# A change to a kernel

A Trainium2 kernel in Tile for eight cores. Each change is traced through the code before it is run; then its result is given, and at the end why.

## The inputs

From the reference program:

~~~python
kernel_name = 'mk_adj_resnorm_d2_adj_r2_9e34f1'
~~~

The reference program's inputs, by name, type and shape, before any split over the cores:

~~~text
x: bfloat16 [4096, 256]
adj: bfloat16 [4096, 4096]
L0_gnn_Wks: bfloat16 [8, 256, 64]
L0_gnn_Wqs: bfloat16 [8, 256, 64]
L0_gnn_Wvs: bfloat16 [8, 256, 64]
L0_gnn_Wo: bfloat16 [8, 64, 256]
L1_gnn_W_neigh: bfloat16 [256, 256]
L1_gnn_b_neigh: bfloat16 [256]
L1_gnn_W_self: bfloat16 [256, 256]
L1_gnn_b_self: bfloat16 [256]
~~~

## The kernel

This version passes the check below.

~~~python
import ml_dtypes
import numpy as np
import concourse.bass as bass
from concourse import mybir
A = mybir.AluOpType
F = mybir.ActivationFunctionType
X = mybir.AxisListType.X
BF = mybir.dt.bfloat16
F32 = mybir.dt.float32
F16 = mybir.dt.float16
U32 = mybir.dt.uint32
TA, TB = 4, 8
P = 128
NI = 4
NH = 8
NT = 32
BIG = 1.0e16
OFF = -1.0e4
CAP = 50.0
LO, HI = 1.0e-25, 1.0e20
def input_shard_spec():
    return {}
def ap_of(t, offset, pattern):
    return bass.AP(t.tensor if hasattr(t, "tensor") else t, offset, pattern)
def kernel(tc, ins, outs):
    nc = tc.nc
    x, adj = ins["x"], ins["adj"]
    Wk, Wq, Wv, Wo = (ins["L0_gnn_" + n] for n in ("Wks", "Wqs", "Wvs", "Wo"))
    Wn, bn = ins["L1_gnn_W_neigh"], ins["L1_gnn_b_neigh"]
    Ws, bs = ins["L1_gnn_W_self"], ins["L1_gnn_b_self"]
    out = outs[0]
    pid = nc.sync.partition_id()
    bfn = ml_dtypes.bfloat16
    cb = np.zeros((P, 5 * P + 2), np.float32)
    cb[:, 0:P] = np.eye(P)
    kk, mm = np.meshgrid(np.arange(P), np.arange(P), indexing="ij")
    cb[:, P:2 * P] = np.where(kk < mm, 0.0, -1.0)
    cb[:, 2 * P:3 * P] = (np.arange(P) - P)[None, :]
    cb[:, 3 * P:4 * P] = np.eye(P)
    cb[:64, 4 * P] = 1.0
    cb[64:, 4 * P + 1] = 1.0
    cb[:, 4 * P + 2:] = 1.0
    cb_d = nc.inline_tensor(cb.astype(bfn), name="cb_c")
    cf = np.zeros((P, 3 * 64), np.float32)
    cf[:, 0:32] = (np.arange(32) % TA != 0)[None, :]
    cf[:, 32:64] = (np.arange(32) % TB != 0)[None, :]
    cf[:, 64:P] = np.concatenate([np.eye(64), np.eye(64)], 0)
    cf[:, P:] = (cf[:, 64:P] - 1) * -OFF
    cf_d = nc.inline_tensor(cf, name="cf_c")
    nid_d = nc.inline_tensor(np.tile(np.arange(8, dtype=np.float32)[:, None, None], (1, P, 1)), name="nid_c")
    xr = x[:, :].rearrange("(p i c) d -> c p i d", i=NI, c=8)
    adr = adj[:, :].rearrange("(p i c) m -> c p i m", i=NI, c=8)
    from contextlib import ExitStack
    with ExitStack() as es:
        cp = es.enter_context(tc.sbuf_pool(name="consts", bufs=1))
        wp = es.enter_context(tc.sbuf_pool(name="work", bufs=2))
        inner = es.enter_context(ExitStack())
        pp = es.enter_context(tc.psum_pool(name="ps", bufs=2))
        adjp = inner.enter_context(tc.sbuf_pool(name="adjp", bufs=1))
        ohp = inner.enter_context(tc.sbuf_pool(name="ohp", bufs=4))
        ep = inner.enter_context(tc.sbuf_pool(name="ep", bufs=4))
        boff = cp.tile([P, 1], F32, name="boff")
        nc.vector.memset(boff[:], OFF)
        b01 = cp.tile([P, 1], F32, name="b01")
        nc.vector.memset(b01[:], 0.01)
        mh5 = cp.tile([P, 1], F32, name="mh5")
        nc.vector.memset(mh5[:], -0.5)
        maskT = cp.tile([P, NI, 12, 64], BF, name="maskT")
        warm = maskT[:, 0].rearrange("p u q -> p (u q)")[:, 0:512]
        nc.vector.memset(warm, 0.0)
        tab = cp.tile([P, 1], F32, name="tab")
        nc.scalar.activation(tab[:], b01[:], F.Exp)
        aT = cp.tile([P, NI, 32, 129], F16, name="aT")
        ids = cp.tile([P, 32], F32, name="ids")
        nc.gpsimd.iota(ids[:], pattern=[[1, 32]], base=-2048, channel_multiplier=32, allow_small_or_imprecise_dtypes=True)
        for i in range(NI):
            nc.gpsimd.tensor_copy(aT[:, i, :, 64], ids[:])
        xg = cp.tile([P, NI, 12, 256], BF, name="xg")
        def heat(n):
            for k in range(n):
                pw = pp.tile([P, 512], F32, name="pw", tag="z%d" % (k % 3), bufs=1)
                nc.tensor.matmul(pw[:], lhsT=warm[:, 0:P], rhs=warm, start=True, stop=True)
        heat(12)
        ao = [adjp.tile([P, 4096], BF, name="ao", bufs=4) for i in range(NI)]
        xo = cp.tile([P, NI, 256], BF, name="xo")
        wq = cp.tile([P, 2, NH, 64], BF, name="wq")
        wk = cp.tile([P, 2, NH, 64], BF, name="wk")
        wv = cp.tile([P, 2, NH, 64], BF, name="wv")
        cbt = cp.tile([P, 5 * P + 2], BF, name="cbt")
        nc.scalar.dma_start(out=cbt[:], in_=cb_d[:, :])
        def load_w(t, w):
            for a in range(2):
                nc.sync.dma_start(out=t[:, a], in_=w[:, a * P:(a + 1) * P, :].rearrange("h p k -> p h k"))
        def load_a(i):
            nc.sync.dma_start(out=ao[i][:], in_=adr[bass.ds(pid, 1), :, i, :].rearrange("c p m -> (c p) m"))
        load_a(0)
        nc.sync.dma_start(out=xo[:], in_=xr[bass.ds(pid, 1)].rearrange("c p i d -> (c p) i d"))
        load_w(wq, Wq)
        load_w(wk, Wk)
        cft = cp.tile([P, 3 * 64], F32, name="cft")
        nc.sync.dma_start(out=cft[:], in_=cf_d[:, :])
        dg16 = cp.tile([P, NI], BF, name="dg16")
        for i in range(NI):
            nc.sync.dma_start(out=dg16[:, i:i + 1], in_=bass.AP(adj, pid * 4097 + i * 8 * 4097, [[32 * 4097, P], [1, 1]]))
        load_a(1)
        load_w(wv, Wv)
        load_a(2)
        wo = cp.tile([P, 4, 256], BF, name="wo")
        nc.sync.dma_start(out=wo[:], in_=Wo[:, :, :].rearrange("(b t) k o -> (t k) b o", t=2))
        wn = cp.tile([P, 2, 256], BF, name="wn")
        ws = cp.tile([P, 2, 256], BF, name="ws")
        nc.sync.dma_start(out=wn[:], in_=Wn[:, :].rearrange("(a p) d -> p a d", p=P))
        nc.sync.dma_start(out=ws[:], in_=Ws[:, :].rearrange("(a p) d -> p a d", p=P))
        brow = cp.tile([P, 2, 256], BF, name="brow")
        nc.sync.dma_start(out=brow[0:1, 0, :], in_=bn[None, :])
        nc.sync.dma_start(out=brow[0:1, 1, :], in_=bs[None, :])
        load_a(3)
        ident, rankm, iom = cbt[:, 0:P], cbt[:, P:2 * P], cbt[:, 2 * P:3 * P]
        idsel, ones = cbt[:, 3 * P:4 * P + 2], cbt[:, 4 * P + 2:]
        def copy(k, dst, src):
            (nc.scalar.copy if k else nc.vector.tensor_copy)(dst, src)
        ring = [0]
        def bank(shape, dt, wide=True):
            tags = ("m", "z0", "sc", "m", "z1", "pk", "m", "z2") if wide else ("m",)
            ring[0] += 1
            tag = tags[ring[0] % len(tags)]
            return pp.tile(shape, dt, name="bk", tag=tag, bufs=3 if tag == "m" else 1)
        def transposes(dst, srcs, k=0, wide=True):
            for j, (d, ss) in enumerate(zip(dst, srcs)):
                pt = bank([P, len(ss), P], BF, wide)
                for e, s1 in enumerate(ss):
                    nc.tensor.transpose(pt[:, e, :], s1, ident)
                copy((j + k) % 2, d, pt[:])
        wkT = cp.tile([P, 4, 256], BF, name="wkT")
        xoT = cp.tile([P, 2, NI, P], BF, name="xoT")
        qT = cp.tile([P, 4, 512], BF, name="qT")
        qps = {}
        def head_blocks(w):
            return [[w[:, a, 2 * b:2 * b + 2, :].rearrange("p h k -> p (h k)") for a in range(2)] for b in range(4)]
        def prep_q():
            transposes([wkT[:, b].rearrange("p (a d) -> p a d", a=2) for b in range(4)], head_blocks(wk))
            transposes([xoT[:, a] for a in range(2)], [[xo[:, i, a * P:(a + 1) * P] for i in range(NI)] for a in range(2)])
            for b in range(4):
                pm = bank([P, 512], F32)
                for a in range(2):
                    nc.tensor.matmul(pm[:], lhsT=wq[:, a, 2 * b:2 * b + 2, :].rearrange("p h k -> p (h k)"),
                                     rhs=xoT[:, a].rearrange("p i q -> p (i q)"), start=(a == 0), stop=(a == 1))
                (nc.scalar.mul if b % 2 else nc.vector.tensor_scalar_mul)(qT[:, b, :], pm[:], 0.125)
        def prep_qp(i, wide=False):
            qps[i] = ep.tile([P, 2, 2, NH, 64], BF, name="qp", bufs=2)
            for a in range(2):
                pm = [bank([P, 4, P], F32, wide) for f in range(2)]
                for b in range(4):
                    for f in range(2):
                        r = slice(64 * f, 64 * f + 64)
                        nc.tensor.matmul(pm[f][:, b, :], lhsT=wkT[r, b, a * P:(a + 1) * P], rhs=qT[r, b, i * P:(i + 1) * P], start=True, stop=True)
                for f in range(2):
                    copy(f if wide else 0, qps[i][:, a, :, f::2, :].rearrange("p g h q -> p h g q"), pm[f][:].rearrange("p h (g q) -> p h g q", g=2))
                yield
        idx = cp.tile([P, NI, 12], U32, name="idx")
        over = cp.tile([P, NI], F32, name="over")
        selfm = cp.tile([P, NI, 64], F32, name="selfm")
        slots = cp.tile([P, NI, 64], BF, name="slots")
        io8 = cp.tile([P, P, 8], BF, name="io8")
        nc.vector.tensor_copy(io8[:], iom.unsqueeze(2).to_broadcast([P, P, 8]))
        def lists_t(i, wide=False):
            v = ao[i][:].rearrange("p (m t) -> p t m", t=32)
            pres = wp.tile([P, 2, 32], BF, name="pres")
            for j, t0 in enumerate(range(0, 32, 3)):
                n = min(3, 32 - t0)
                pt = bank([P, 3, 130], F32, wide)
                for e in range(n):
                    nc.tensor.matmul(pt[:, e], lhsT=v[:, t0 + e, :], rhs=idsel, start=True, stop=True)
                nc.vector.tensor_scalar_min(pres[:, :, t0:t0 + n].rearrange("p g t -> p t g"), pt[:, 0:n, P:P + 2], 1.0)
                o = bass.AP(aT[:].tensor, aT[:, i, t0, 0].offset, [list(aT[:].ap[0]), [129, n], [65, 2], [1, 64]])
                copy(j % (2 if wide else 4) != 1, o, pt[:, 0:n, 0:P].rearrange("p t (g q) -> p t g q", g=2))
                yield
            incl = wp.tile([P, 64], BF, name="incl")
            pf = pres[:].rearrange("p g t -> p (g t)")
            nc.vector.tensor_tensor_scan(incl[:], cft[:, 0:64], pf, 0.0, op0=A.mult, op1=A.add)
            ps = pp.tile([P, 512], F32, name="ps", tag="m", bufs=3)
            nc.tensor.matmul(ps[:, 0:64], lhsT=rankm, rhs=pf, start=True, stop=False)
            nc.tensor.matmul(ps[:, 0:64], lhsT=ones, rhs=incl[:], start=False, stop=True)
            nc.vector.scalar_tensor_tensor(slots[:, i, :], pf, -128.0, ps[:, 0:64], op0=A.mult, op1=A.add)
            ov = wp.tile([P, 64], F32, name="ov")
            nc.vector.tensor_tensor_reduce(ov[:], ps[:, 0:64], pf, 1.0, 0.0, op0=A.mult, op1=A.max, accum_out=over[:, i:i + 1])
            sw = wp.tile([P, 1], F32, name="sw")
            nc.vector.tensor_scalar_mul(sw[:], dg16[:, i:i + 1], float(np.log1p(-np.exp(-0.01))))
            nc.vector.scalar_tensor_tensor(selfm[:, i, :], cft[:, 64:P], sw[:], cft[:, P:], op0=A.mult, op1=A.add)
            yield
        def lists_u(i):
          for us in ([0, 1], [2, 3], [4, 5], [6, 7], [8, 9], [10, 11]) if i == 0 else ([0, 1, 2, 3], [4, 5, 6, 7], [8, 9, 10, 11]):
            pk = pp.tile([P, 4, 65], F32, name="pk", tag="pk", bufs=1)
            inA = us[0] < 8
            for e, u in enumerate(us):
                ts = [u * TA + k for k in range(TA)] if inA else [(u - 8) * TB + k for k in range(TB)]
                if not inA or e % 2 == 0:
                    oh = ohp.tile([P, P, 8], BF, name="oh")
                    col = ts[0] if inA else 32 + ts[0]
                    nc.vector.tensor_tensor(oh[:], io8[:], slots[:, i, col:col + 8].unsqueeze(1).to_broadcast([P, P, 8]), op=A.is_equal)
                for k, t in enumerate(ts):
                    nc.tensor.matmul(pk[:, e, :], lhsT=oh[:, :, t % 8], rhs=aT[:, i, t, 0:65] if inA else aT[:, i, t, 64:129],
                                     start=(k == 0), stop=(k == len(ts) - 1))
                    yield
            (m0, i0), n = (0, 64) if inA else (1, 0), len(us)
            nc.vector.tensor_scalar_add(idx[:, i, us[0]:us[0] + n], pk[:, 0:n, i0], 2048.0)
            nc.scalar.activation(maskT[:, i, us[0]:us[0] + n, :], pk[:, 0:n, m0:m0 + 64], F.Identity, bias=boff[:], scale=-OFF)
            for u in us:
                nc.gpsimd.indirect_dma_start(out=xg[:, i, u, :256], out_offset=None, in_=x[:, :],
                                             in_offset=bass.IndirectOffsetOnAxis(ap=idx[:, i, u:u + 1], axis=0))
        zTs = {}
        lsum = cp.tile([P, NI, 2, 4], F32, name="lsum")
        def bc(m):
            return m.unsqueeze(1).to_broadcast([P, NH, 64])
        pselfs, zs, xts, lastexp = {}, {}, {}, [None]
        def qrhs(a, i, g):
            return qps[i][:, a, g].rearrange("p h q -> p (h q)")
        def capped_exp(e1, sc, m, **kw):
            e0 = ep.tile([P, NH, 64], F32, name="e0", bufs=3)
            nc.vector.scalar_tensor_tensor(e0[:], sc[:].rearrange("p (h q) -> p h q", h=NH), CAP, bc(m), op0=A.min, op1=A.add)
            return nc.scalar.activation(e1[:], e0[:], F.Exp, **kw)
        def attn_self(i):
            sc = pp.tile([P, 512], F32, name="sc", tag="sc", bufs=1)
            for a in range(2):
                for g in range(2):
                    r = slice(64 * g, 64 * g + 64)
                    nc.tensor.matmul(sc[r, :], lhsT=xoT[:, a, i, r], rhs=qrhs(a, i, g), start=(a == 0), stop=(a == 1))
            pselfs[i] = ep.tile([P, NH, 64], BF, name="pself", bufs=2)
            capped_exp(pselfs[i], sc, selfm[:, i, :], bias=b01[:])
        def fetch(i, u):
            pt = pp.tile([P, 2, P], BF, name="ptx", tag="m", bufs=3)
            for a in range(2):
                nc.tensor.transpose(pt[:, a, :], xg[:, i, u, a * P:(a + 1) * P], ident)
            xts[i, u] = ep.tile([P, 2, P], BF, name="xt")
            nc.scalar.copy(xts[i, u][:], pt[:])
        def zacc(z, lhs, rhs, start, stop, r=slice(0, P)):
            for b in range(4):
                w = lhs[:, 2 * b:2 * b + 2, :].rearrange("p h q -> p (h q)")
                nc.tensor.matmul(z[b // 2][:, b % 2, :], lhsT=w, rhs=rhs, start=start and b % 2 == 0, stop=stop and b % 2 == 1)
                nc.tensor.matmul(z[2][:, b:b + 1], lhsT=w, rhs=ones[r, 0:1], start=start and b == 0, stop=stop and b == 3)
        def attn_u(i, u):
            g = 0 if u < 8 else 1
            xt = xts.pop((i, u))
            sc = pp.tile([P, 512], F32, name="sc", tag="sc", bufs=1)
            for a in range(2):
                nc.tensor.matmul(sc[:], lhsT=xt[:, a, :], rhs=qrhs(a, i, g), start=(a == 0), stop=(a == 1))
            e1 = ep.tile([P, NH, 64], BF, name="e1")
            lastexp[0] = capped_exp(e1, sc, maskT[:, i, u, :])
            return e1
        def attn_z(i, u, e1):
            g = 0 if u < 8 else 1
            if u in (0, 8):
                zs[i, g] = [pp.tile([P, 2, 256] if b < 2 else [P, 4], F32, name="z%d" % b, tag="z%d" % b, bufs=1) for b in range(3)]
                r = slice(64 * g, 64 * g + 64)
                zacc(zs[i, g], pselfs[i][r], xo[r, i, :], True, False, r)
            zacc(zs[i, g], e1, xg[:, i, u, :256], False, u in (7, 11))
            if u in (7, 11):
                finish_z(i, g)
        def finish_z(i, g):
            z = zs.pop((i, g))
            rl = wp.tile([P, 4], F32, name="rl")
            zn = ep.tile([P, 4, 256], BF, name="zn", bufs=2)
            nc.vector.tensor_scalar_max(lsum[:, i, g, :], z[2][:], 1.0e-30)
            nc.vector.reciprocal(rl[:], lsum[:, i, g, :])
            for b in range(4):
                (nc.vector.tensor_scalar_mul if b % 2 else nc.scalar.mul)(zn[:, b, :], z[b // 2][:, b % 2, :], rl[:, b:b + 1])
            r = slice(64 * g, 64 * g + 64)
            if g == 0:
                zTs[i] = ep.tile([P, 2, NH, P], BF, name="zT", bufs=2)
            for a in range(2):
                pt = pp.tile([P, 4, P], BF, name="pt", tag="m", bufs=3)
                for b in range(4):
                    nc.tensor.transpose(pt[:, b, :], zn[:, b, a * P:(a + 1) * P], ident)
                copy(a, zTs[i][:, a, :, r], pt[:].rearrange("p b (h q) -> p (b h) q", h=2))
        wnT = cp.tile([P, 2, 256], BF, name="wnT")
        wsT = cp.tile([P, 2, 256], BF, name="wsT")
        def prep_n():
            for t, w in ((wnT, wn), (wsT, ws)):
                transposes([t[:, a].rearrange("p (o d) -> p o d", o=2) for a in range(2)],
                           [[w[:, o, a * P:(a + 1) * P] for o in range(2)] for a in range(2)], wide=False)
        rdeg = cp.tile([P, NI], F32, name="rdeg")
        dsum = cp.tile([P, NI, 4], F32, name="dsum")
        def degree(i, k, behind):
            with tc.issue_after(behind.ins):
                nc.scalar.activation(ao[i][:, 1024 * k:1024 * k + 1024], ao[i][:, 1024 * k:1024 * k + 1024], F.Copy, accum_out=dsum[:, i, k:k + 1])
            if k == 3:
                nc.vector.tensor_reduce(rdeg[:, i:i + 1], dsum[:, i, :], axis=X, op=A.add)
                nc.vector.tensor_scalar_add(rdeg[:, i:i + 1], rdeg[:, i:i + 1], 1e-5)
                nc.vector.reciprocal(rdeg[:, i:i + 1], rdeg[:, i:i + 1])
        def layernorm(dst, src, dst2=None):
            st = wp.tile([P, 6], F32, name="st")
            nc.vector.bn_stats(st[:], src)
            mv = wp.tile([P, 2], F32, name="mv")
            nc.vector.bn_aggr(mv[:], st[:])
            ve = wp.tile([P, 1], F32, name="ve")
            nc.vector.tensor_scalar_add(ve[:], mv[:, 1:2], 1e-5)
            rs = wp.tile([P, 1], F32, name="rs")
            nc.gpsimd.tensor_tensor(rs[:], ve[:], mh5[:], op=A.pow)
            nc.vector.tensor_scalar(dst, src, mv[:, 0:1], rs[:], op0=A.subtract, op1=A.mult)
            if dst2 is not None:
                nc.vector.tensor_scalar(dst2, src, mv[:, 0:1], rs[:], op0=A.subtract, op1=A.mult)
        mine = cp.tile([P, NI, 256], BF, name="mine")
        x1f = cp.tile([P, NI, 256], F32, name="x1f")
        every = cp.tile([P, NI, 8, 256], BF, name="every")
        wslf = cp.tile([P, NI, 256], F32, name="wslf")
        x1T = cp.tile([P, 2, NI, P], BF, name="x1T")
        def epilogue(i, pool):
            zT = zTs.pop(i)
            po = pp.tile([P, 4, P], F32, name="po", tag="m", bufs=3)
            for b in range(4):
                for a in range(2):
                    for h in range(2):
                        nc.tensor.matmul(po[64 * h:64 * h + 64, b, :], lhsT=wv[:, a, 2 * b + h, :], rhs=zT[:, a, 2 * b + h, :], start=(a == 0), stop=(a == 1))
            oT = pool.tile([P, 4, P], BF, name="oT", bufs=2)
            nc.scalar.copy(oT[:], po[:])
            pm = pp.tile([P, 512], F32, name="pm", tag="m", bufs=3)
            for b in range(4):
                nc.tensor.matmul(pm[:, :256], lhsT=oT[:, b, :], rhs=wo[:, b, :], start=(b == 0), stop=(b == 3))
            r1 = wp.tile([P, 256], F32, name="r1")
            nc.vector.tensor_tensor(r1[:], pm[:, :256], xo[:, i, :], op=A.add)
            layernorm(mine[:, i, :], r1[:], x1f[:, i, :])
        def self_part(i):
            transposes([x1T[:, :, i, :]], [[mine[:, i, a * P:(a + 1) * P] for a in range(2)]], wide=False)
            pn = pp.tile([P, 512], F32, name="pn", tag="m", bufs=3)
            for a in range(2):
                nc.tensor.matmul(pn[:, :256], lhsT=x1T[:, a, i, :], rhs=wsT[:, a, :], start=(a == 0), stop=False)
            for k in range(2):
                nc.tensor.matmul(pn[:, :256], lhsT=ones[0:1, :], rhs=brow[0:1, k, :], start=False, stop=(k == 1))
            nc.scalar.copy(wslf[:, i, :], pn[:, :256])
        def dense(fb):
            xa = every[:].rearrange("p i c d -> p (i c) d")
            nc.sync.dma_start(out=xa, in_=x[:, :].rearrange("(t p) d -> p t d", p=P))
            xT = fb.tile([P, 2, 4096], BF, name="xT")
            for t in range(0, NT, 2):
                transposes([xT[:, a, t * P:(t + 2) * P].rearrange("p (t q) -> p t q", t=2) for a in range(2)],
                           [[xa[:, t + e, a * P:(a + 1) * P] for e in range(2)] for a in range(2)], wide=False)
            row = fb.tile([P, 1], F32, name="row")
            iot = fb.tile([P, 512], F32, name="iot")
            nc.gpsimd.iota(iot[:], pattern=[[1, 512]], base=0, channel_multiplier=-32, allow_small_or_imprecise_dtypes=True)
            nc.sync.dma_start(out=row[:], in_=nid_d[bass.ds(pid, 1)].rearrange("c p o -> (c p) o"))
            for i in range(NI):
                bias = fb.tile([P, 4096], BF, name="bias")
                nc.sync.dma_start(out=bias[:], in_=adr[bass.ds(pid, 1), :, i, :].rearrange("c p m -> (c p) m"))
                for n in range(8):
                    b = bias[:, n * 512:(n + 1) * 512]
                    eye = fb.tile([P, 512], F32, name="eye")
                    nc.vector.tensor_scalar(eye[:], iot[:], float(n * 512 - 8 * i), row[:], op0=A.add, op1=A.is_equal)
                    nc.vector.tensor_tensor(b, b, eye[:], op=A.max)
                    nc.vector.tensor_scalar(b, b, 1.0, BIG, op0=A.subtract, op1=A.mult)
                    nc.vector.scalar_tensor_tensor(b, eye[:], 0.01, b, op0=A.mult, op1=A.add)
                zTs[i] = fb.tile([P, 2, NH, P], BF, name="zTd")
                for h in range(NH):
                    r = slice(64 * (h % 2), 64 * (h % 2) + 64)
                    qh = fb.tile([P, 2, P], BF, name="qh")
                    for a in range(2):
                        pm = bank([P, 512], F32, wide=False)
                        nc.tensor.matmul(pm[:, 0:P], lhsT=wkT[r, h // 2, a * P:(a + 1) * P], rhs=qT[r, h // 2, i * P:(i + 1) * P], start=True, stop=True)
                        nc.vector.tensor_copy(qh[:, a, :], pm[:, 0:P])
                    sc = fb.tile([P, 4096], F32, name="scd")
                    for n in range(8):
                        pm = bank([P, 512], F32, wide=False)
                        for a in range(2):
                            nc.tensor.matmul(pm[:], lhsT=qh[:, a, :], rhs=xT[:, a, n * 512:(n + 1) * 512], start=(a == 0), stop=(a == 1))
                        nc.vector.tensor_tensor(sc[:, n * 512:(n + 1) * 512], pm[:], bias[:, n * 512:(n + 1) * 512], op=A.add)
                    nm = fb.tile([P, 1], F32, name="nm")
                    nc.vector.tensor_reduce(nm[:], sc[:], axis=X, op=A.max, negate=True)
                    pr = fb.tile([P, 4096], BF, name="pr")
                    l = fb.tile([P, 1], F32, name="l")
                    nc.scalar.activation(pr[:], sc[:], F.Exp, bias=nm[:], accum_out=l[:])
                    rl = fb.tile([P, 1], F32, name="rld")
                    nc.vector.reciprocal(rl[:], l[:])
                    nc.vector.tensor_scalar_mul(pr[:], pr[:], rl[:])
                    pz = [pp.tile([P, 512], F32, name="pzd", tag="z%d" % a, bufs=1) for a in range(2)]
                    for t in range(0, NT, 4):
                        prT = fb.tile([P, 4, P], BF, name="prT")
                        transposes([prT[:]], [[pr[:, (t + e) * P:(t + e + 1) * P] for e in range(4)]], wide=False)
                        for e in range(4):
                            for a in range(2):
                                nc.tensor.matmul(pz[a][:, :P], lhsT=xa[:, t + e, a * P:(a + 1) * P], rhs=prT[:, e, :], start=(t + e == 0), stop=(t + e == NT - 1))
                    for a in range(2):
                        copy(a, zTs[i][:, a, h, :], pz[a][:, :P])
                epilogue(i, fb)
                self_part(i)
            with tc.collective(replica_groups=[list(range(8))], shared_outs=[every[:]], sems=NI) as cc:
                for i in range(NI):
                    cc.remote_dma_broadcast_einops(every[:, i], mine[:, i, :], remote_sem=cc.sems[i], repeat="R p f -> S p R f")
                    cc.wait_inc(cc.sems[i], 16, acquire=[every[:, i]])
        def pull(gen, n):
            for _ in range(n):
                if next(gen, "end") == "end":
                    return
        pull(lists_t(0, wide=True), 99)
        g0 = lists_u(0)
        pull(g0, 8)
        prep_q()
        pull(prep_qp(0, wide=True), 99)
        pull(g0, 99)
        steps = [(i, u) for i in range(NI) for u in range(12)]
        for (i, u) in steps[:3]:
            fetch(i, u)
        ok = cp.tile([P, 2], BF, name="ok")
        oks = cp.tile([P, 8, 2], BF, name="oks")
        flag = cp.tile([P, 1], U32, name="flag")
        def verdict(cc):
            lf = lsum[:].rearrange("p i g b -> p (i g b)")
            v = wp.tile([P, 36], F32, name="v", bufs=1)
            nc.vector.tensor_scalar(v[:, 0:32], lf, LO, None, op0=A.is_ge)
            nc.vector.scalar_tensor_tensor(v[:, 0:32], lf, HI, v[:, 0:32], op0=A.is_le, op1=A.mult)
            nc.vector.tensor_scalar(v[:, 32:36], over[:], 127.5, None, op0=A.is_le)
            nc.vector.tensor_reduce(ok[:, 0:1], v[:], axis=X, op=A.min)
            nc.vector.tensor_copy(ok[:, 1:2], ok[:, 0:1])
            cc.remote_dma_broadcast_einops(oks[:], ok[:], remote_sem=cc.sems[NI], repeat="R p f -> S p R f")
            cc.wait_inc(cc.sems[NI], 16, acquire=[oks[:]])
        with tc.collective(replica_groups=[list(range(8))], shared_outs=[every[:], oks[:]], sems=NI + 1) as cc:
            def send(i):
                cc.remote_dma_broadcast_einops(every[:, i], mine[:, i, :], remote_sem=cc.sems[i], repeat="R p f -> S p R f")
                cc.wait_inc(cc.sems[i], 16, acquire=[every[:, i]])
            e1s = {}
            for k, (i, u) in enumerate(steps):
                if u == 0:
                    more = i + 1 < NI
                    gt, gu, gq = (lists_t(i + 1), lists_u(i + 1), prep_qp(i + 1)) if more else [iter(())] * 3
                    attn_self(i)
                if k + 3 < len(steps):
                    fetch(*steps[k + 3])
                e1s[k] = attn_u(i, u)
                if k > 1:
                    attn_z(*steps[k - 2], e1s.pop(k - 2))
                if u < 3:
                    pull(gt, 4)
                else:
                    pull(gu, 8)
                if 6 <= u < 8:
                    pull(gq, 1)
                if u == 11:
                    pull(gu, 99)
                if i == 0 and u == 10:
                    prep_n()
                if u == 4 and i > 0:
                    epilogue(i - 1, ep)
                    send(i - 1)
                if u == 9 and i > 0:
                    self_part(i - 1)
            attn_z(*steps[-2], e1s.pop(len(steps) - 2))
            attn_z(*steps[-1], e1s.pop(len(steps) - 1))
            epilogue(NI - 1, ep)
            send(NI - 1)
            verdict(cc)
            for i in range(NI):
                for k in range(4):
                    degree(i, k, lastexp[0])
        self_part(NI - 1)
        inner.close()
        lp = es.enter_context(tc.sbuf_pool(name="late", bufs=1))
        def all_verdicts():
            pv = pp.tile([P, 512], F32, name="pv", tag="m", bufs=3)
            nc.tensor.matmul(pv[:, 0:16], lhsT=ones, rhs=oks[:].rearrange("p r f -> p (r f)"), start=True, stop=True)
            mn = wp.tile([P, 1], F32, name="mn", bufs=1)
            nc.vector.tensor_reduce(mn[:], pv[:, 0:16], axis=X, op=A.min)
            nc.vector.tensor_scalar(flag[:], mn[:], 127.5, None, op0=A.is_lt)
        hT = cp.tile([P, 2, 512], BF, name="hT")
        mine2 = cp.tile([P, NI, 256], BF, name="mine2")
        every2 = lp.tile([P, NI, 8, 256], BF, name="every2")
        outr = out[:, :].rearrange("(p i c) d -> i p c d", i=NI, c=8)
        def gather_tiles(pz, i2, f):
            for c in range(8):
                t = c + 8 * i2
                o = bass.AP(aT[:].tensor, aT[:, 2 * f, t, 0].offset, [list(aT[:].ap[0]), [32 * 129, 2], [65, 2], [1, 64]])
                for a in range(2):
                    nc.tensor.matmul(pz[f][a][:, 0:256].rearrange("p (i g q) -> p i g q", i=2, g=2), lhsT=every[:, i2, c, a * P:(a + 1) * P],
                                     rhs=o, start=(i2 == 0 and c == 0), stop=(i2 == 3 and c == 7))
        def second_layer():
            pz = [[pp.tile([P, 512], F32, name="pz", tag=("z0", "z1", "z2", "pk")[2 * f + a], bufs=1) for a in range(2)] for f in range(2)]
            for i2 in range(3):
                for f in range(2):
                    gather_tiles(pz, i2, f)
            with tc.collective(replica_groups=[list(range(8))], shared_outs=[every2[:]], sems=NI) as cc:
                for i in range(NI):
                    if i % 2 == 0:
                        gather_tiles(pz, 3, i // 2)
                        for a in range(2):
                            copy(a, hT[:, a, i * P:(i + 2) * P], pz[i // 2][a][:, 0:256])
                    pn = pp.tile([P, 512], F32, name="pn", tag="sc", bufs=1)
                    for a in range(2):
                        nc.tensor.matmul(pn[:, :256], lhsT=hT[:, a, i * P:(i + 1) * P], rhs=wnT[:, a, :], start=(a == 0), stop=(a == 1))
                    hn = wp.tile([P, 256], F32, name="hn")
                    nc.vector.scalar_tensor_tensor(hn[:], pn[:, :256], rdeg[:, i:i + 1], wslf[:, i, :], op0=A.mult, op1=A.add)
                    r2 = wp.tile([P, 256], F32, name="r2")
                    nc.vector.scalar_tensor_tensor(r2[:], hn[:], 0.0, x1f[:, i, :], op0=A.max, op1=A.add)
                    layernorm(mine2[:, i, :], r2[:])
                    cc.remote_dma_broadcast_einops(every2[:, i], mine2[:, i, :], remote_sem=cc.sems[i], repeat="R p f -> S p R f")
                    cc.wait_inc(cc.sems[i], 16, acquire=[every2[:, i]])
                    if i == 0:
                        first_post()
            for i in range(NI):
                nc.sync.dma_start(out=outr[i], in_=every2[:, i])
        first_post = all_verdicts
        second_layer()
        first_post = lambda: None
        unsafe = nc.values_load(flag[0:1, 0:1], min_val=0, max_val=1)
        with tc.If(unsafe != 0):
            with tc.sbuf_pool(name="dense", bufs=1) as fb:
                dense(fb)
            second_layer()
~~~

## The check

Each version is built for the chip and then run in the instruction-level simulator with its race detector on. The run must end, and the outputs must be finite and agree with the reference within bounds. A version can fail by a data race, a semaphore race, a deadlock, NaN or inf, wrong values, a read of memory that it has not written, or a refusal by the build. The simulator fills memory that was never written with NaN and refuses most reads of bytes that still belong to an earlier tile. Tile gives a tile its slot at its first write; tiles of one tag take their slots in the order in which the code first writes them, while other ready work may be reordered; a deadlock over slots is found when the kernel is built.

## Change 1, to the kernel above

~~~diff
--- before.py
+++ after.py
@@ -15,7 +15,7 @@
 NH = 8
 NT = 32
 BIG = 1.0e16
-OFF = -1.0e4
+OFF = -8192.0
 CAP = 50.0
 LO, HI = 1.0e-25, 1.0e20
 def input_shard_spec():
@@ -70,18 +70,18 @@
         nc.vector.memset(warm, 0.0)
         tab = cp.tile([P, 1], F32, name="tab")
         nc.scalar.activation(tab[:], b01[:], F.Exp)
-        aT = cp.tile([P, NI, 32, 129], F16, name="aT")
+        aT = cp.tile([P, NI, 32, 130], F16, name="aT")
         ids = cp.tile([P, 32], F32, name="ids")
         nc.gpsimd.iota(ids[:], pattern=[[1, 32]], base=-2048, channel_multiplier=32, allow_small_or_imprecise_dtypes=True)
         for i in range(NI):
-            nc.gpsimd.tensor_copy(aT[:, i, :, 64], ids[:])
+            nc.gpsimd.tensor_copy(aT[:, i, :, 0:130:129], ids[:].unsqueeze(2).to_broadcast([P, 32, 2]))
         xg = cp.tile([P, NI, 12, 256], BF, name="xg")
         def heat(n):
             for k in range(n):
                 pw = pp.tile([P, 512], F32, name="pw", tag="z%d" % (k % 3), bufs=1)
                 nc.tensor.matmul(pw[:], lhsT=warm[:, 0:P], rhs=warm, start=True, stop=True)
         heat(12)
-        ao = [adjp.tile([P, 4096], BF, name="ao", bufs=4) for i in range(NI)]
+        ao = [adjp.tile([P, 4096], BF, name="ao", bufs=3) for i in range(NI)]
         xo = cp.tile([P, NI, 256], BF, name="xo")
         wq = cp.tile([P, 2, NH, 64], BF, name="wq")
         wk = cp.tile([P, 2, NH, 64], BF, name="wk")
@@ -172,8 +172,7 @@
                 for e in range(n):
                     nc.tensor.matmul(pt[:, e], lhsT=v[:, t0 + e, :], rhs=idsel, start=True, stop=True)
                 nc.vector.tensor_scalar_min(pres[:, :, t0:t0 + n].rearrange("p g t -> p t g"), pt[:, 0:n, P:P + 2], 1.0)
-                o = bass.AP(aT[:].tensor, aT[:, i, t0, 0].offset, [list(aT[:].ap[0]), [129, n], [65, 2], [1, 64]])
-                copy(j % (2 if wide else 4) != 1, o, pt[:, 0:n, 0:P].rearrange("p t (g q) -> p t g q", g=2))
+                copy(j % (2 if wide else 4) != 1, aT[:, i, t0:t0 + n, 1:129], pt[:, 0:n, 0:P])
                 yield
             incl = wp.tile([P, 64], BF, name="incl")
             pf = pres[:].rearrange("p g t -> p (g t)")
@@ -199,10 +198,10 @@
                     col = ts[0] if inA else 32 + ts[0]
                     nc.vector.tensor_tensor(oh[:], io8[:], slots[:, i, col:col + 8].unsqueeze(1).to_broadcast([P, P, 8]), op=A.is_equal)
                 for k, t in enumerate(ts):
-                    nc.tensor.matmul(pk[:, e, :], lhsT=oh[:, :, t % 8], rhs=aT[:, i, t, 0:65] if inA else aT[:, i, t, 64:129],
+                    nc.tensor.matmul(pk[:, e, :], lhsT=oh[:, :, t % 8], rhs=aT[:, i, t, 0:65] if inA else aT[:, i, t, 65:130],
                                      start=(k == 0), stop=(k == len(ts) - 1))
                     yield
-            (m0, i0), n = (0, 64) if inA else (1, 0), len(us)
+            (m0, i0), n = (1, 0) if inA else (0, 64), len(us)
             nc.vector.tensor_scalar_add(idx[:, i, us[0]:us[0] + n], pk[:, 0:n, i0], 2048.0)
             nc.scalar.activation(maskT[:, i, us[0]:us[0] + n, :], pk[:, 0:n, m0:m0 + 64], F.Identity, bias=boff[:], scale=-OFF)
             for u in us:
@@ -272,21 +271,12 @@
                 for b in range(4):
                     nc.tensor.transpose(pt[:, b, :], zn[:, b, a * P:(a + 1) * P], ident)
                 copy(a, zTs[i][:, a, :, r], pt[:].rearrange("p b (h q) -> p (b h) q", h=2))
-        wnT = cp.tile([P, 2, 256], BF, name="wnT")
-        wsT = cp.tile([P, 2, 256], BF, name="wsT")
+        wns = cp.tile([P, 2, 512], BF, name="wns")
         def prep_n():
-            for t, w in ((wnT, wn), (wsT, ws)):
-                transposes([t[:, a].rearrange("p (o d) -> p o d", o=2) for a in range(2)],
+            for k, w in enumerate((wn, ws)):
+                transposes([wns[:, a, 256 * k:256 * k + 256].rearrange("p (o d) -> p o d", o=2) for a in range(2)],
                            [[w[:, o, a * P:(a + 1) * P] for o in range(2)] for a in range(2)], wide=False)
         rdeg = cp.tile([P, NI], F32, name="rdeg")
-        dsum = cp.tile([P, NI, 4], F32, name="dsum")
-        def degree(i, k, behind):
-            with tc.issue_after(behind.ins):
-                nc.scalar.activation(ao[i][:, 1024 * k:1024 * k + 1024], ao[i][:, 1024 * k:1024 * k + 1024], F.Copy, accum_out=dsum[:, i, k:k + 1])
-            if k == 3:
-                nc.vector.tensor_reduce(rdeg[:, i:i + 1], dsum[:, i, :], axis=X, op=A.add)
-                nc.vector.tensor_scalar_add(rdeg[:, i:i + 1], rdeg[:, i:i + 1], 1e-5)
-                nc.vector.reciprocal(rdeg[:, i:i + 1], rdeg[:, i:i + 1])
         def layernorm(dst, src, dst2=None):
             st = wp.tile([P, 6], F32, name="st")
             nc.vector.bn_stats(st[:], src)
@@ -301,9 +291,15 @@
                 nc.vector.tensor_scalar(dst2, src, mv[:, 0:1], rs[:], op0=A.subtract, op1=A.mult)
         mine = cp.tile([P, NI, 256], BF, name="mine")
         x1f = cp.tile([P, NI, 256], F32, name="x1f")
-        every = cp.tile([P, NI, 8, 256], BF, name="every")
         wslf = cp.tile([P, NI, 256], F32, name="wslf")
-        x1T = cp.tile([P, 2, NI, P], BF, name="x1T")
+        yg = cp.tile([P, NI, 9, 258], BF, name="yg")
+        last = cp.tile([P, 8, 258], BF, name="last")
+        nc.gpsimd.memset(yg[:, :, :, 256:258], 1.0)
+        nc.gpsimd.memset(last[:, :, 256:258], 1.0)
+        y_d = [nc.dram_tensor("y_d%d" % i, [4096, 256], BF) for i in range(3)]
+        y_r = [y_d[i][:, :].rearrange("(p i c) f -> i p c f", i=NI, c=8)[i] for i in range(3)]
+        for i in (1, 2):
+            nc.sync.dma_start(out=y_d[i][2048:2049, :], in_=x[2048:2049, :])
         def epilogue(i, pool):
             zT = zTs.pop(i)
             po = pp.tile([P, 4, P], F32, name="po", tag="m", bufs=3)
@@ -318,17 +314,19 @@
                 nc.tensor.matmul(pm[:, :256], lhsT=oT[:, b, :], rhs=wo[:, b, :], start=(b == 0), stop=(b == 3))
             r1 = wp.tile([P, 256], F32, name="r1")
             nc.vector.tensor_tensor(r1[:], pm[:, :256], xo[:, i, :], op=A.add)
-            layernorm(mine[:, i, :], r1[:], x1f[:, i, :])
-        def self_part(i):
-            transposes([x1T[:, :, i, :]], [[mine[:, i, a * P:(a + 1) * P] for a in range(2)]], wide=False)
+            xb = wp.tile([P, 256], BF, name="xb")
+            layernorm(xb[:], r1[:], x1f[:, i, :])
+            xbT = wp.tile([P, 2, P], BF, name="xbT")
+            transposes([xbT[:]], [[xb[:, a * P:(a + 1) * P] for a in range(2)]], wide=False)
             pn = pp.tile([P, 512], F32, name="pn", tag="m", bufs=3)
             for a in range(2):
-                nc.tensor.matmul(pn[:, :256], lhsT=x1T[:, a, i, :], rhs=wsT[:, a, :], start=(a == 0), stop=False)
+                nc.tensor.matmul(pn[:], lhsT=xbT[:, a, :], rhs=wns[:, a, :], start=(a == 0), stop=False)
             for k in range(2):
-                nc.tensor.matmul(pn[:, :256], lhsT=ones[0:1, :], rhs=brow[0:1, k, :], start=False, stop=(k == 1))
-            nc.scalar.copy(wslf[:, i, :], pn[:, :256])
+                nc.tensor.matmul(pn[:, 256:512], lhsT=ones[0:1, :], rhs=brow[0:1, k, :], start=False, stop=(k == 1))
+            nc.vector.tensor_copy(mine[:, i, :], pn[:, 0:256])
+            nc.scalar.copy(wslf[:, i, :], pn[:, 256:512])
         def dense(fb):
-            xa = every[:].rearrange("p i c d -> p (i c) d")
+            xa = yg[:].rearrange("p i u d -> p (i u d)")[:, 0:8192].rearrange("p (t d) -> p t d", d=256)
             nc.sync.dma_start(out=xa, in_=x[:, :].rearrange("(t p) d -> p t d", p=P))
             xT = fb.tile([P, 2, 4096], BF, name="xT")
             for t in range(0, NT, 2):
@@ -341,6 +339,7 @@
             for i in range(NI):
                 bias = fb.tile([P, 4096], BF, name="bias")
                 nc.sync.dma_start(out=bias[:], in_=adr[bass.ds(pid, 1), :, i, :].rearrange("c p m -> (c p) m"))
+                nc.vector.tensor_reduce(rdeg[:, i:i + 1], bias[:], axis=X, op=A.add)
                 for n in range(8):
                     b = bias[:, n * 512:(n + 1) * 512]
                     eye = fb.tile([P, 512], F32, name="eye")
@@ -380,11 +379,12 @@
                     for a in range(2):
                         copy(a, zTs[i][:, a, h, :], pz[a][:, :P])
                 epilogue(i, fb)
-                self_part(i)
-            with tc.collective(replica_groups=[list(range(8))], shared_outs=[every[:]], sems=NI) as cc:
+            with tc.collective(replica_groups=[list(range(8))], shared_outs=[y_all], sems=NI) as cc:
                 for i in range(NI):
-                    cc.remote_dma_broadcast_einops(every[:, i], mine[:, i, :], remote_sem=cc.sems[i], repeat="R p f -> S p R f")
-                    cc.wait_inc(cc.sems[i], 16, acquire=[every[:, i]])
+                    cc.remote_dma_broadcast_einops(y_all[:, i], mine[:, i, :], remote_sem=cc.sems[i], repeat="R p f -> S p R f")
+                    cc.wait_inc(cc.sems[i], 16, acquire=[y_all[:, i]])
+        y_all = yg[:].rearrange("p i u d -> p (i u d)")[:, 0:8192].rearrange("p (i c d) -> p i c d", c=8, d=256)
+        every2 = xg[:].rearrange("p i u d -> p (i u d)")[:, 0:8192].rearrange("p (i c d) -> p i c d", c=8, d=256)
         def pull(gen, n):
             for _ in range(n):
                 if next(gen, "end") == "end":
@@ -398,23 +398,37 @@
         steps = [(i, u) for i in range(NI) for u in range(12)]
         for (i, u) in steps[:3]:
             fetch(i, u)
-        ok = cp.tile([P, 2], BF, name="ok")
-        oks = cp.tile([P, 8, 2], BF, name="oks")
-        flag = cp.tile([P, 1], U32, name="flag")
-        def verdict(cc):
-            lf = lsum[:].rearrange("p i g b -> p (i g b)")
-            v = wp.tile([P, 36], F32, name="v", bufs=1)
-            nc.vector.tensor_scalar(v[:, 0:32], lf, LO, None, op0=A.is_ge)
-            nc.vector.scalar_tensor_tensor(v[:, 0:32], lf, HI, v[:, 0:32], op0=A.is_le, op1=A.mult)
-            nc.vector.tensor_scalar(v[:, 32:36], over[:], 127.5, None, op0=A.is_le)
-            nc.vector.tensor_reduce(ok[:, 0:1], v[:], axis=X, op=A.min)
-            nc.vector.tensor_copy(ok[:, 1:2], ok[:, 0:1])
-            cc.remote_dma_broadcast_einops(oks[:], ok[:], remote_sem=cc.sems[NI], repeat="R p f -> S p R f")
-            cc.wait_inc(cc.sems[NI], 16, acquire=[oks[:]])
-        with tc.collective(replica_groups=[list(range(8))], shared_outs=[every[:], oks[:]], sems=NI + 1) as cc:
+        with tc.collective(replica_groups=[list(range(8))], shared_outs=[r for r in y_r] + [last[:, :, 0:256]], sems=NI) as cc:
             def send(i):
-                cc.remote_dma_broadcast_einops(every[:, i], mine[:, i, :], remote_sem=cc.sems[i], repeat="R p f -> S p R f")
-                cc.wait_inc(cc.sems[i], 16, acquire=[every[:, i]])
+                dst = y_r[i] if i < 3 else last[:, :, 0:256]
+                cc.remote_dma_broadcast_einops(dst, mine[:, i, :], remote_sem=cc.sems[i], repeat="R p f -> S p R f")
+            def receive(i):
+                cc.wait_inc(cc.sems[i], 16, acquire=[y_r[i] if i < 3 else last[:, :, 0:256]])
+            def y_gathers(i, j):
+                for k, u in enumerate((2 * i, 2 * i + 1, 8 + i)):
+                    nc.gpsimd.indirect_dma_start(out=yg[:, j, 3 * i + k, :256], out_offset=None, in_=y_d[i][:, :],
+                                                 in_offset=bass.IndirectOffsetOnAxis(ap=idx[:, j, u:u + 1], axis=0))
+                    yield
+            def all_gathers():
+                receive(0)
+                for i, j in ((0, 0), (0, 1), (0, 2), (1, 0), (1, 1), (0, 3), (1, 2), (1, 3), (2, 0), (2, 1), (2, 2), (2, 3)):
+                    if (i, j) == (1, 0):
+                        receive(1)
+                    if (i, j) == (2, 0):
+                        receive(2)
+                    yield from y_gathers(i, j)
+            gy = all_gathers()
+            quota = {}
+            for u in range(8, 12):
+                quota[1, u] = 1
+            for u in range(0, 5):
+                quota[2, u] = 1
+            for u in range(7, 12):
+                quota[2, u] = 1
+            for u in range(0, 5):
+                quota[3, u] = 2
+            for u in range(6, 12):
+                quota[3, u] = 2
             e1s = {}
             for k, (i, u) in enumerate(steps):
                 if u == 0:
@@ -439,66 +453,83 @@
                 if u == 4 and i > 0:
                     epilogue(i - 1, ep)
                     send(i - 1)
-                if u == 9 and i > 0:
-                    self_part(i - 1)
+                pull(gy, quota.get((i, u), 0))
+                if u == 11:
+                    nc.vector.tensor_scalar(maskT[:, i], maskT[:, i], -1.0 / OFF, 1.0, op0=A.mult, op1=A.add)
             attn_z(*steps[-2], e1s.pop(len(steps) - 2))
             attn_z(*steps[-1], e1s.pop(len(steps) - 1))
             epilogue(NI - 1, ep)
             send(NI - 1)
-            verdict(cc)
-            for i in range(NI):
-                for k in range(4):
-                    degree(i, k, lastexp[0])
-        self_part(NI - 1)
+            pull(gy, 99)
+            receive(NI - 1)
         inner.close()
-        lp = es.enter_context(tc.sbuf_pool(name="late", bufs=1))
+        ok = cp.tile([P, 2], BF, name="ok")
+        oks = cp.tile([P, 8, 2], BF, name="oks")
+        flag = cp.tile([P, 1], U32, name="flag")
+        def verdict(cc):
+            lf = lsum[:].rearrange("p i g b -> p (i g b)")
+            v = wp.tile([P, 36], F32, name="v", bufs=1)
+            nc.vector.tensor_scalar(v[:, 0:32], lf, LO, None, op0=A.is_ge)
+            nc.vector.scalar_tensor_tensor(v[:, 0:32], lf, HI, v[:, 0:32], op0=A.is_le, op1=A.mult)
+            nc.vector.tensor_scalar(v[:, 32:36], over[:], 127.5, None, op0=A.is_le)
+            nc.vector.tensor_reduce(ok[:, 0:1], v[:], axis=X, op=A.min)
+            nc.vector.tensor_copy(ok[:, 1:2], ok[:, 0:1])
+            cc.remote_dma_broadcast_einops(oks[:], ok[:], remote_sem=cc.sems[NI], repeat="R p f -> S p R f")
+            cc.wait_inc(cc.sems[NI], 16, acquire=[oks[:]])
         def all_verdicts():
             pv = pp.tile([P, 512], F32, name="pv", tag="m", bufs=3)
             nc.tensor.matmul(pv[:, 0:16], lhsT=ones, rhs=oks[:].rearrange("p r f -> p (r f)"), start=True, stop=True)
             mn = wp.tile([P, 1], F32, name="mn", bufs=1)
             nc.vector.tensor_reduce(mn[:], pv[:, 0:16], axis=X, op=A.min)
             nc.vector.tensor_scalar(flag[:], mn[:], 127.5, None, op0=A.is_lt)
-        hT = cp.tile([P, 2, 512], BF, name="hT")
         mine2 = cp.tile([P, NI, 256], BF, name="mine2")
-        every2 = lp.tile([P, NI, 8, 256], BF, name="every2")
         outr = out[:, :].rearrange("(p i c) d -> i p c d", i=NI, c=8)
-        def gather_tiles(pz, i2, f):
-            for c in range(8):
-                t = c + 8 * i2
-                o = bass.AP(aT[:].tensor, aT[:, 2 * f, t, 0].offset, [list(aT[:].ap[0]), [32 * 129, 2], [65, 2], [1, 64]])
-                for a in range(2):
-                    nc.tensor.matmul(pz[f][a][:, 0:256].rearrange("p (i g q) -> p i g q", i=2, g=2), lhsT=every[:, i2, c, a * P:(a + 1) * P],
-                                     rhs=o, start=(i2 == 0 and c == 0), stop=(i2 == 3 and c == 7))
-        def second_layer():
-            pz = [[pp.tile([P, 512], F32, name="pz", tag=("z0", "z1", "z2", "pk")[2 * f + a], bufs=1) for a in range(2)] for f in range(2)]
-            for i2 in range(3):
-                for f in range(2):
-                    gather_tiles(pz, i2, f)
-            with tc.collective(replica_groups=[list(range(8))], shared_outs=[every2[:]], sems=NI) as cc:
+        def accs():
+            return [pp.tile([P, 512], F32, name="po", tag=("z0", "z1", "z2", "pk")[i], bufs=1) for i in range(NI)]
+        def list_tiles(po, i):
+            for k in range(3):
+                for j in (0, 2, 1):
+                    u = 2 * k + j if j < 2 else 8 + k
+                    r = slice(0, 64) if j < 2 else slice(64, P)
+                    nc.tensor.matmul(po[r, 0:257], lhsT=maskT[:, i, u, :], rhs=yg[:, i, 3 * k + j, 0:257], start=(k == 0 and j != 1), stop=False)
+        def adj_tile(i, t):
+            return aT[:, i, t, 1:129]
+        def finish(po, i, deg):
+            dg = wp.tile([P, 1], F32, name="dg")
+            nc.vector.tensor_scalar_add(dg[:], deg, 1e-5)
+            rd = wp.tile([P, 1], F32, name="rd")
+            nc.vector.reciprocal(rd[:], dg[:])
+            hn = wp.tile([P, 256], F32, name="hn")
+            nc.vector.scalar_tensor_tensor(hn[:], po[:, :256], rd[:], wslf[:, i, :], op0=A.mult, op1=A.add)
+            r2 = wp.tile([P, 256], F32, name="r2")
+            nc.vector.scalar_tensor_tensor(r2[:], hn[:], 0.0, x1f[:, i, :], op0=A.max, op1=A.add)
+            layernorm(mine2[:, i, :], r2[:])
+        def exchange(post, check):
+            with tc.collective(replica_groups=[list(range(8))], shared_outs=[every2] + ([oks[:]] if check else []), sems=NI + check) as cc:
                 for i in range(NI):
-                    if i % 2 == 0:
-                        gather_tiles(pz, 3, i // 2)
-                        for a in range(2):
-                            copy(a, hT[:, a, i * P:(i + 2) * P], pz[i // 2][a][:, 0:256])
-                    pn = pp.tile([P, 512], F32, name="pn", tag="sc", bufs=1)
-                    for a in range(2):
-                        nc.tensor.matmul(pn[:, :256], lhsT=hT[:, a, i * P:(i + 1) * P], rhs=wnT[:, a, :], start=(a == 0), stop=(a == 1))
-                    hn = wp.tile([P, 256], F32, name="hn")
-                    nc.vector.scalar_tensor_tensor(hn[:], pn[:, :256], rdeg[:, i:i + 1], wslf[:, i, :], op0=A.mult, op1=A.add)
-                    r2 = wp.tile([P, 256], F32, name="r2")
-                    nc.vector.scalar_tensor_tensor(r2[:], hn[:], 0.0, x1f[:, i, :], op0=A.max, op1=A.add)
-                    layernorm(mine2[:, i, :], r2[:])
+                    post(i)
                     cc.remote_dma_broadcast_einops(every2[:, i], mine2[:, i, :], remote_sem=cc.sems[i], repeat="R p f -> S p R f")
+                    if i == 1 and check:
+                        verdict(cc)
                     cc.wait_inc(cc.sems[i], 16, acquire=[every2[:, i]])
-                    if i == 0:
-                        first_post()
             for i in range(NI):
                 nc.sync.dma_start(out=outr[i], in_=every2[:, i])
-        first_post = all_verdicts
-        second_layer()
-        first_post = lambda: None
+        po = accs()
+        for i in range(NI):
+            list_tiles(po[i], i)
+        def post_lists(i):
+            for c in range(8):
+                nc.tensor.matmul(po[i][:, 0:257], lhsT=adj_tile(i, c + 24), rhs=last[:, c, 0:257], start=False, stop=(c == 7))
+            finish(po[i], i, po[i][:, 256:257])
+        exchange(post_lists, 1)
+        all_verdicts()
         unsafe = nc.values_load(flag[0:1, 0:1], min_val=0, max_val=1)
         with tc.If(unsafe != 0):
             with tc.sbuf_pool(name="dense", bufs=1) as fb:
                 dense(fb)
-            second_layer()
+            pd = accs()
+            def post_dense(i):
+                for t in range(NT):
+                    nc.tensor.matmul(pd[i][:, 0:256], lhsT=adj_tile(i, t), rhs=y_all[:, t // 8, t % 8, :], start=(t == 0), stop=(t == NT - 1))
+                finish(pd[i], i, rdeg[:, i:i + 1])
+            exchange(post_dense, 0)
~~~

### Trace

1. The hunks in order.
 - `OFF` becomes -8192.0 (`boff`, `maskT`, `cf`).
 - `aT` rows grow from 129 to 130 columns, with ids at columns 0 and 129.
 - `ao` goes from four slots to three.
 - `lists_t` copies into columns 1:129; `lists_u` reads 0:65 or 65:130 and swaps the mask and id offsets.
 - `wnT`/`wsT` merge into `wns`; `degree` and `dsum` go.
 - `every` and `x1T` go; `yg`, `last` and DRAM `y_d0..2` appear, with two row-2048 writes.
 - `epilogue` absorbs `self_part` and puts y = x1·Wn in `mine`.
 - `dense` uses `yg` as scratch and fills `rdeg`; `every2` becomes a view of `xg`.
 - The first collective sends into `y_r[i]` and `last`; `gy` gathers with quotas; `maskT` is rescaled at u = 11.
 - `verdict` moves into `exchange`; `list_tiles`, `post_lists` and `post_dense` replace `second_layer`.

2. Is the mask exact? `scale=-OFF, bias=boff` gives 8192·pk - 8192, so 0 or -8192, both exact in bf16. The rescale `-1.0 / OFF, 1.0` gives 1 or 0. It sits after `attn_u(i, 11)` in code, the last additive reader of `maskT[:, i]`, so it is a tracked write after read. `selfm` is 0 or -8192 plus a small term, and exp of about -8000 is 0. Exact.

3. `aT` columns. `0:130:129` selects 0 and 129, shape [P,32,2], matching the broadcast of `ids`. For inA, 0:65 holds the id then q 0..63, so `(1, 0)` is right. Otherwise 65:130 holds q 64..127 then the id, so `(0, 64)` is right. Ids -2048..2047 are exact in fp16. An empty slot gives pk = 0, so idx = 2048.

4. Three `ao` slots for four tiles: can `load_a(3)` block its own release? It waits for `ao[0]`, whose accessors are now only `load_a(0)` and the matmuls of `lists_t(0)`; `degree`, the late reader, is gone. Those matmuls need `cbt`, `ao[0]` and PSUM banks used earlier by `heat`. None needs `ao[3]`, and later ready work can be scheduled while that write waits. `dense` reloads adjacency into `bias`. There is no cycle.

5. Space. Constants lose `every` 16384, `x1T` 2048, `hT` 2048 and 64 for `dsum`; they gain `yg` 4·9·258·2 = 18576, `last` 4128 and `aT` 256: +2416 bytes. `wp` gains about 2 KiB for `xb` and `xbT`, plus small tiles. The inner phase loses 8192 from `ao`, and the late phase loses the 16384-byte `every2`. Both phases shrink. PSUM tags still total eight banks.

6. `epilogue`: `prep_n` runs at (0,10), before `epilogue(0)` at (1,4), so `wns` is written. `pn[:]` is 512 fp32, one bank, started at a = 0; the bias matmuls add into 256:512 without start, onto bits already set. y is 0:256 and self plus biases 256:512. The Vector and Scalar reads of one bank are ones Tile serializes. The three "m" slots turn over through po, pm, the transpose and pn in sequence.

7. Which rows do gathers meet? Column index is m·32 + t. Chunk i covers t = 8i..8i+7, and `y_gathers` takes u = 2i, 2i+1 (four tiles each) and 8+i (eight). `y_r[i]` covers rows p·32 + i·8 + c, the same set. An empty slot reads row 2048 = 64·32, which is chunk 0, c = 0. `y_d0` gets it from the exchange; `y_d1` and `y_d2` get it from `out=y_d[i][2048:2049, :]`. That value is finite and meets mask 0. No NaN row is reachable through these indices.

8. Quota run. (1,8)..(1,11) gives 4 pulls and (2,0)..(2,4) gives 5: nine, exhausting (0,0), (0,1), (0,2). `receive(0)` runs at (1,8), after `send(0)` at (1,4). Pull 10 at (2,7) is (1,0), so `receive(1)` follows `send(1)` at (2,4). Pull 16 at (3,0) starts (0,3), and `idx[:, 3]` was completed by `pull(gu, 99)` at (2,11). Pull 25 at (3,6) is (2,0), after `send(2)` at (3,4). Six steps of two end at pull 36 = 12·3. Every wait follows its own core's send, and no send depends on a later wait.

9. Semaphores: each `cc.sems[i]` has one send and one `wait_inc` of 16. `exchange(post_lists, 1)` has five, with `cc.sems[NI]` for `verdict`. `verdict(cc)` at i = 1 waits after its own broadcast, and `all_verdicts` reads `oks` after the collective. No semaphore is shared between streams.

10. Could gathers race the exchange? They read `y_d[i][:, :]`, and `acquire=[y_r[i]]` names rows of the same tensor, so the wait precedes them. Peers write rows disjoint from row 2048, whose local write is another access to that tensor. That Tile follows a raw `nc.dram_tensor` as it follows tiles is not shown by a printed line; the verdict does not rest on a contrary guess. The Trainium skill's debugging page counts a remote DMA into HBM among remote writes, so that destination is physically possible; no crossbar transpose appears in the kernel.

11. `list_tiles` in PSUM. For k = 0, j = 0 starts partitions 0:64, j = 2 starts 64:128, and j = 1 accumulates. The Trainium skill's PSUM page says `first_mm` clears the bank only on the quadrants written, so the second start spares quadrants 0 and 1. Width 257 is 1028 bytes, inside a bank. `post_lists` then adds c = 0..7 over 128 partitions without start; every bit in columns 0..256 is set. `yg[:, i, 3k+j]` matches the write `yg[:, j, 3*i + k]` after renaming.

12. Degree: column 256 of `yg` and `last` is memset to 1.0; gathers and sends touch 0:256 only. Nine list products plus eight tiles from chunk 3 (`c + 24`) sum all 32 tiles, so `po[:, 256:257]` is the degree. Lists 6, 7 and 11 are not needed. `adj_tile` is fp16 against bf16, both two-byte operands, as in the existing `oh` by `aT` product with the roles exchanged.

13. Reuse of `xg`: `every2` takes 8192 of 12288 elements. Peers may write only after ready signals for `shared_outs=[every2]`, which follow this core's reads by `fetch` and `attn_z`. In `dense`, `y_all` overwrites the ones columns, but `post_dense` reads 0:256 and uses `rdeg`, reduced before `bias` is altered. The names `y_all` and `pd` exist before their calls.

14. Weighing: nothing traced leads to a certain fault. The riskiest new access is the gather from partly written `y_d1`/`y_d2`; the row-2048 DMA and `acquire=[y_r[i]]` close it. Residual doubt lies in DRAM dependency tracking and collectives into DRAM. The forecast is a pass.

Verdict before the run: it passes the check (chance of passing: 72 in 100).

### Result

The version passed the check.

## Why change 1 passed

A near version read memory that it had not written, or went out of bounds:

~~~text
concourse.bass_interp.WorkerFailure: Worker process crashed during simulation: 1 (exit code 1), 2 (exit code 1), 3 (exit code 1), 4 (exit code 1), 7 (exit code 1), 8 (exit code 1)
Worker 1 raised RuntimeError: Attempt to read data for psum tensor po_2768 (id: 265) accessed memory that's potentially conflicting with
- pk_2060 (line 192, id: 204)
(The other workers' errors are in this exception's `raised`, and on stderr.)
~~~

From that version to this one:

~~~diff
--- before.py
+++ after.py
@@ -489,8 +489,8 @@
         def list_tiles(po, i):
             for k in range(3):
-                for j in range(3):
+                for j in (0, 2, 1):
                     u = 2 * k + j if j < 2 else 8 + k
                     r = slice(0, 64) if j < 2 else slice(64, P)
-                    nc.tensor.matmul(po[r, 0:257], lhsT=maskT[:, i, u, :], rhs=yg[:, i, 3 * k + j, 0:257], start=(k == 0 and j == 0), stop=False)
+                    nc.tensor.matmul(po[r, 0:257], lhsT=maskT[:, i, u, :], rhs=yg[:, i, 3 * k + j, 0:257], start=(k == 0 and j != 1), stop=False)
         def adj_tile(i, t):
             return aT[:, i, t, 1:129]
~~~

The most fragile place is the first matmul of each output half in `list_tiles`. `list_tiles` writes one `po` bank through two partition ranges: j = 0 and 1 go to `slice(0, 64)`, j = 2 to `slice(64, P)`. By the Trainium skill's PSUM page, `first_mm` clears the bits of the whole 2 KiB bank, but only on the quadrants written, and a matmul without it adds wherever a bit is still set.

`start=(k == 0 and j != 1)` gives each half its own first matmul: j = 0 for quadrants 0 and 1, j = 2 for quadrants 2 and 3. Neither clears the other's bits, and all later products, including the eight over `last`, add.

The near version had `start=(k == 0 and j == 0)`, so partitions 64 to 127 were never started. Its matmul there adds to what the bank held wherever an earlier tile left the bits set. `accs` takes the tags `"z0", "z1", "z2", "pk"`, and the message reports a `po` read that conflicts with `pk_2060`: likely `po[3]`, which reuses the `pk` bank. The order `(0, 2, 1)` is not what decides; by the page's quadrant rule, `range(3)` with the same start condition would also do (not run). On a chip, the near version would likely add stale sums without an error (not run).

The trace in hindsight. Step 11 decided it: it found that each half has its own start and that the second start spares quadrants 0 and 1, which is what the near version lacked. Step 14 named the `y_d` gathers as the riskiest access, while the near failure lay in the start flags.

Step 9 is false in "`verdict(cc)` at i = 1 waits after its own broadcast": `wait_inc` only declares 16 counts and holds no engine; later accesses to `oks` wait. Step 1 is loose in "y = x1·Wn": `prep_n` transposes `wn` into `wns`, so `mine` holds x1 times the transpose of `Wn`.

Step 10 left open whether Tile follows the raw DRAM tensors, and step 13 relied on ready signals that no printed line shows. The pass raised no race for either in the simulator; it says nothing about the chip.

To carry over. When one PSUM tile is accumulated through several partition ranges, check that the first matmul on each group of quadrants has `start=True`, and that no later start in that bank falls on quadrants holding a sum that later matmuls still add to.
